# A change to a kernel

A Trainium2 kernel in raw Bass. Each change is traced through the code before it is run; then its result is given, and at the end why.

## The inputs

The reference program's inputs, by name, type and shape:

~~~text
L0_attn_x: float32 [4, 512, 128]
L0_attn_mask: int32 [4, 128]
L0_attn_Wq: float32 [128, 128]
L0_attn_bq: float32 [128]
L0_attn_Wk: float32 [128, 128]
L0_attn_bk: float32 [128]
L0_attn_Wv: float32 [128, 128]
L0_attn_bv: float32 [128]
L0_attn_Wo: float32 [128, 128]
L0_attn_bo: float32 [128]
L0_attn_embK: float32 [129, 8]
L0_attn_embV: float32 [129, 8]
L0_ffn_w_gate: float32 [352, 128]
L0_ffn_w_up: float32 [352, 128]
L0_ffn_w_down: float32 [128, 352]
~~~

## The kernel

This version passes the check below. Parts that the changes do not touch are left out, as marked.

~~~python
from contextlib import ExitStack
import concourse.bass as bass
from concourse import mybir
F32 = mybir.dt.float32
BF16 = mybir.dt.bfloat16
U32 = mybir.dt.uint32
ALU = mybir.AluOpType
ACT = mybir.ActivationFunctionType
AX = mybir.AxisListType
B, S, H = 4, 512, 128
NH, DK = 16, 8
MRP = 64
VOCAB = 2 * MRP + 1
F = 352
BLK = 16
P = 128
QT = S // P
UNITS = B * QT
HEADS = UNITS * NH
GRP = 4
GROUPS = HEADS // GRP
PAIRS = [(0, 0), (0, 1), (1, 0), (1, 1), (0, 2), (2, 0)]
ROWS = len(PAIRS) * DK
KCOLS = S + 3 * P
QKCOLS = S + KCOLS
HALF = 2 * P
WIN = 2 * P
AHEAD = 3
LRING = 4
PRING = 2 * NH
BRING = 4
DRING = 2
XT = 3 * P - 1
FCH = [(0, P), (P, P), (2 * P, F - 2 * P)]
LN_EPS = 1e-5
TINY = 1e-12
BELOW_ONE = 1.0 - 2.0 ** -24
ROUND = 0.75 * 2.0 ** 23
EXPONENT = 0x7F800000
BIG = 3.0e38
LAG_EXP, LAG_T, LAG_EV, LAG_PV = 1, 3, 4, 8
UNIT_JOBS = {"xq": 7, "gate": 8, "up": 10, "ht": 30, "down": 32, "pvt": 28, "at": 41, "wo": 47}
BATCH_JOBS = {"xn": 1, "q": 4, "v": 17, "k": 20}
RELV, RELV_SLOTS = 20, 12
RELV_STEPS = 16
W_SLOT = 3
TAIL = 52
SLOTS = HEADS - NH + TAIL
def due(n, offset):
    u, o = divmod(n - offset, NH)
    return u if o == 0 and 0 <= u < UNITS else None
def due_batch(n, offset):
    b, o = divmod(n - offset, QT * NH)
    return b + 1 if o == 0 and 0 <= b < B - 1 else None
def plan_jobs():
    jobs = [("wqk", -1), ("xn", 0), ("q", 0), ("k", 0), ("v", 0)]
    for n in range(SLOTS):
        if 0 <= n - W_SLOT < 3:
            jobs.append(("wffn", n - W_SLOT))
        jobs += [(name, due(n, at)) for name, at in UNIT_JOBS.items() if due(n, at) is not None]
        jobs += [(name, due_batch(n, at)) for name, at in BATCH_JOBS.items() if due_batch(n, at) is not None]
    return {job: i for i, job in enumerate(jobs)}
def build(nc, x, Wq, bq, Wk, bk, Wv, bv, Wo, bo, embK, embV, w_gate, w_up, w_down, out):
    JOB = plan_jobs()
    x_u = x.rearrange("b (t p) h -> (b t) p h", p=P)
    out_u = out.rearrange("b (t p) h -> (b t) p h", p=P)
    with ExitStack() as ctx:
        def sb(name, shape, dt=F32):
            return ctx.enter_context(nc.sbuf_tensor(name, shape, dt))
        def bank(name):
            return ctx.enter_context(nc.psum_tensor(name, [P, 512], F32))
        def sem(name):
            return ctx.enter_context(nc.semaphore(name))
        d_parts = nc.dram_tensor("d_parts", (2, 3, P, QKCOLS), BF16).ap()
        d_skew = nc.dram_tensor("d_skew", (BRING, GRP, P, WIN), F32).ap()
        d_embv = nc.dram_tensor("d_embv", (XT, DK), F32).ap()
        d_ends = nc.dram_tensor("d_ends", (2, NH, DK), F32).ap()
        d_table = nc.dram_tensor("d_table", (len(PAIRS), DK, P), BF16).ap()
# ... lines 79 to 81 left out
        own_row = sb("own_row", [P, GRP])
        wT = sb("wT", [P, 4, P])
        gate_up_w = sb("gate_up_w", [P, 2, F])
        down_w = sb("down_w", [P, 3, P])
        rel_k = sb("rel_k", [2 * ROWS, P], BF16)
        rel_vl = sb("rel_vl", [P, P * DK])
        rel_vr = sb("rel_vr", [P, P * DK])
        ends_col = sb("ends_col", [P, 2])
        bias_col = sb("bias_col", [P, 4])
        v_bias = sb("v_bias", [P, 3, P])
        bo_row = sb("bo_row", [P, P])
        eps = sb("eps", [P, 1])
        xn = sb("xn", [P, UNITS, P])
        xnT = sb("xnT", [P, S + MRP])
        qk32 = sb("qk32", [P, QKCOLS])
        qk_parts = sb("qk_parts", [P, 3, QKCOLS], BF16)
        q_st = sb("q_st", [2 * ROWS, 2, NH, HALF], BF16)
        k_st = sb("k_st", [2 * ROWS, 2, NH // 2, KCOLS], BF16)
        vv = sb("vv", [P, 2, 7, NH, DK + 1])
        d_rows = sb("d_rows", [P, DRING, GRP, P])
        steps = sb("steps", [P, GRP, P])
        win = sb("win", [P, BRING, GRP, WIN])
        lrow = sb("lrow", [P, LRING, S])
        mins = sb("mins", [P, 8, 4])
        pT = sb("pT", [P, PRING, QT, P])
        amax = sb("amax", [P, 2, F // BLK])
        qscale = sb("qscale", [P, 2, F // BLK])
        qrecip = sb("qrecip", [P, 2, F // BLK])
        t_a = sb("t_a", [P, F])
        t_b = sb("t_b", [P, F])
        xq = sb("xq", [P, P])
        xqT = sb("xqT", [P, P])
        f_e = sb("f_e", [P, F])
        f_g = sb("f_g", [P, F])
        hq = sb("hq", [P, F])
        hqT = sb("hqT", [P, 3, P])
        ffn_e = sb("ffn_e", [P, P])
        ffn_f = sb("ffn_f", [P, P])
        ffn_gate = sb("ffn_gate", [P, 2, P])
        pv_sb = sb("pv_sb", [P, 512])
        pv_q = sb("pv_q", [P, NH, DK])
        rinv = sb("rinv", [P, NH])
        relT = sb("relT", [P, NH, GRP, DK])
        att = sb("att", [P, P])
        attT = sb("attT", [P, P])
        x_end = sb("x_end", [P, P])
        y_end = sb("y_end", [P, 2, P])
        spare = pT[:, NH:PRING, :, :].rearrange("p a b c -> p (a b c)")
        WC = 6 * P + F
        w_in = spare[:, 0:WC]
        w_t = spare[:, WC:2 * WC]
        w_m = spare[:, 2 * WC:3 * WC]
        w_att = spare[:, 3 * WC:3 * WC + 4 * P].rearrange("p (a b) -> p a b", b=P)
        xs = spare[:, 4 * WC:4 * WC + UNITS * P].rearrange("p (u h) -> p u h", h=P)
        WB = WC // BLK
        at = 3 * WC + 4 * P
        w_amax = spare[:, at:at + WB]
        w_scale = spare[:, at + WB:at + 2 * WB]
        w_recip = spare[:, at + 2 * WB:at + 3 * WB]
        stats = spare[:, 4 * WC + UNITS * P:4 * WC + UNITS * P + 6 * UNITS].rearrange("p (u s) -> p u s", s=6)
        at = 4 * WC + UNITS * P + 6 * UNITS
        ends_v = spare[:, at:at + 2 * P].rearrange("p (e c) -> p e c", e=2)
        own_src = spare[:, at + 2 * P:at + 3 * P].rearrange("p (a b) -> p a b", b=32)
        et = spare[0:DK, at + 3 * P:at + 3 * P + VOCAB]
        et_d = spare[0:DK, at + 5 * P:at + 6 * P]
        at = at + 6 * P
        et_parts = spare[0:DK, at:at + 3 * P].bitcast(BF16).rearrange("d (a r) -> d a r", a=len(PAIRS))
        at = at + 3 * P
        mv = spare[:, at:at + 2 * UNITS].rearrange("p (u s) -> p u s", s=2)
        rstd = spare[:, at + 2 * UNITS:at + 4 * UNITS].rearrange("p (s u) -> p s u", s=2)
        assert at + 4 * UNITS <= NH * QT * P
        p_s = [bank(f"p_s{i}") for i in range(2)]
        p_t = [bank(f"p_t{i}") for i in range(2)]
        p_r = bank("p_r")
        p_pv = bank("p_pv")
        p_rv = bank("p_rv")
        p_m = bank("p_m")
# ... lines 159 to 209 left out
        t_t = sem("probs_transposed")
        a_t = sem("probs_copied")
        t_pv = sem("pv_group_done")
        t_rv = sem("rel_values_done")
        m_full = sem("job_written")
        m_free = sem("job_read")
        v_q = [sem("quant_x_vector_steps"), sem("quant_h_vector_steps")]
        g_q = [sem("quant_x_pool_steps"), sem("quant_h_pool_steps")]
        v_f = sem("silu_reciprocals")
        g_f = sem("silu_times_up")
        v_o = sem("output_silu_reciprocals")
        g_o = sem("output_gates")
        v_pv = sem("pv_copied")
        v_rel = sem("rel_values_transposed")
        g_att = sem("attention_steps")
        g_end = sem("end_steps")
        quant = [(xq[:, :], xqT[:, :], xq[:, :], P), (t_a[:, :], t_b[:, :], hq[:, :], F)]
        def job_full(eng, name, i):
            eng.wait_ge(m_full, JOB[(name, i)] + 1)
        def job_free(eng, name, i):
            if JOB[(name, i)]:
                eng.wait_ge(m_free, JOB[(name, i)])
        def window_pieces(qt):
            if qt == 0:
                return [(P, None, 320), (0, P, P), (448, MRP, MRP)]
            if qt == QT - 1:
                return [(0, None, 256), (448, None, 64), (256, 0, 192)]
            if qt == 1:
                return [(256, None, 256), (0, 0, 256)]
            return [(0, None, 2), (128, 0, 256)]
        pieces = [len(window_pieces(qt)) for qt in range(QT)]
        def acc_before(n):
            u, h = divmod(n, NH)
            return sum(pieces[v % QT] for v in range(u)) * NH + h * pieces[u % QT]
        def rel_needs(eng, n_group):
            hb = n_group * GRP // (2 * NH)
            eng.wait_ge(s_ql[hb % 2], 16 * 12 * (hb // 2 + 1))
        block = ctx.enter_context(nc.Block())
        @block.sync
        def _(sp):
# ... lines 250 to 274 left out
            def zero_background(i):
                sp.dma_start(d_skew[i].rearrange("g p c -> p g c"),
                             zeros[:, :].unsqueeze(1).to_broadcast([P, GRP, WIN])).then_inc(s_z, 16)
# ... lines 278 to 280 left out
            def write_q_parts(b):
                sp.wait_ge(vg_sub, 4 * b + 2)
                sp.wait_ge(a_cast, 2 * b + 2)
                if b >= 2:
                    sp.wait_ge(s_ql[0], 16 * 12 * (b - 1))
                    sp.wait_ge(s_ql[1], 16 * 12 * (b - 1))
                sp.dma_start(d_parts[b % 2].rearrange("a p c -> p a c")[:, :, 0:S],
                             qk_parts[:, :, 0:S]).then_inc(s_pq[b % 2], 16)
            def write_k_parts(b):
                sp.wait_ge(vg_sub, 4 * b + 4)
                sp.wait_ge(v_cast, 2 * b + 2)
                if b >= 2:
                    sp.wait_ge(s_kl[b % 2], 16 * 12 * (b // 2))
                sp.dma_start(d_parts[b % 2].rearrange("a p c -> p a c")[:, :, S:QKCOLS],
                             qk_parts[:, :, S:QKCOLS]).then_inc(s_pk[b % 2], 16)
            def load_k(b, i):
                if i == 0:
                    sp.wait_ge(s_pk[b % 2], 16 * (b // 2 + 1))
                    if b >= 2:
                        sp.wait_ge(t_s, NH * QT * (b - 1))
                e, g = divmod(i, len(PAIRS))
                r0, a = e * ROWS + g * DK, PAIRS[g][1]
                src = d_parts[b % 2, a].rearrange("(m e d) c -> e d m c", e=2, d=DK)[e, :, :, S:QKCOLS]
                sp.dma_start(k_st[r0:r0 + DK, b % 2, :, :], src).then_inc(s_kl[b % 2], 16)
            def load_q(hb, i):
                b = hb // 2
                if i == 0:
                    sp.wait_ge(s_pq[b % 2], 16 * (b // 2 + 1))
                    sp.wait_ge(g_qz, 1 if hb == 0 else 2)
                    if hb >= 2:
                        sp.wait_ge(t_s, 2 * NH * (hb - 1))
                e, g = divmod(i, len(PAIRS))
                r0, a = e * ROWS + g * DK, PAIRS[g][0]
                c0 = HALF * (hb % 2)
                src = d_parts[b % 2, a].rearrange("(m e d) c -> e d m c", e=2, d=DK)[e, :, :, c0:c0 + HALF]
                sp.dma_start(q_st[r0:r0 + DK, hb % 2, e::2, :], src).then_inc(s_ql[hb % 2], 16)
            def write_d(g):
                sp.wait_ge(g_d, 2 * (g + 1))
                if g < BRING:
                    sp.wait_ge(s_z, 16 * (g + 1))
                if g >= BRING:
                    sp.wait_ge(s_br[g % BRING], 16 * (g // BRING))
                dst = bass.AP(d_skew.tensor, d_skew.offset + (g % BRING) * GRP * P * WIN,
                              [[WIN + 1, P], [P * WIN, GRP], [1, P]])
                sp.dma_start(dst, d_rows[:, g % DRING, :, :]).then_inc(s_dw[g % BRING], 16)
            def load_window(g):
                sp.wait_ge(s_dw[g % BRING], 16 * (g // BRING + 1))
                if g >= BRING:
                    sp.wait_ge(v_l, GRP * (g - BRING + 1))
                sp.dma_start(win[:, g % BRING, :, :], d_skew[g % BRING].rearrange("g p c -> p g c"))\
                  .then_inc(s_br[g % BRING], 16)
# ... lines 332 to 338 left out
            for i in range(12):
                load_k(0, i)
            for g in range(AHEAD):
                write_d(g)
                if g + 1 < BRING:
# ... lines 344 to 352 left out
            for n in range(SLOTS):
                g = n // GRP + AHEAD
                if n % GRP == 2 and AHEAD < g <= GROUPS:
                    write_d(g - 1)
                if n % GRP == 0 and AHEAD + 1 < g <= GROUPS + 1:
                    load_window(g - 2)
                if due_batch(n, 12):
# ... lines 360 to 383 left out
        def _(pool):
# ... lines 385 to 403 left out
            def finish_weights():
                pool.wait_ge(v_w, 7)
                pool.tensor_tensor(w_t, w_t, w_m, ALU.subtract).then_inc(g_w, 1)
                pool.wait_ge(g_w, 1)
                pool.tensor_tensor(w_t.rearrange("p (b k) -> p b k", k=BLK), w_t.rearrange("p (b k) -> p b k", k=BLK),
                                   w_scale.unsqueeze(2).to_broadcast([P, WB, BLK]), ALU.mult).then_inc(g_w, 1)
            def split_first(b, name):
                cast, step, lo, hi = (a_cast, 0, 0, S) if name == "q" else (v_cast, 2, S, QKCOLS)
                pool.wait_ge(cast, 2 * b + 1)
                pool.tensor_tensor(qk32[:, lo:hi], qk32[:, lo:hi], qk_parts[:, 0, lo:hi], ALU.subtract).then_inc(vg_sub, 1)
            def split_second(b, name):
                cast, step, lo, hi = (a_cast, 0, 0, S) if name == "q" else (v_cast, 2, S, QKCOLS)
                pool.wait_ge(vg_sub, 4 * b + step + 1)
                pool.wait_ge(cast, 2 * b + 2)
                pool.tensor_tensor(qk_parts[:, 2, lo:hi], qk32[:, lo:hi], qk_parts[:, 1, lo:hi], ALU.subtract)\
                    .then_inc(vg_sub, 1)
            def quant_t(kind, u, src):
                t, _, _, width = quant[kind]
                nb = width // BLK
                pool.wait_ge(v_q[kind], 6 * u + 3)
                if u:
                    pool.wait_ge(g_q[kind], 3 * u)
                    if kind == 0:
                        pool.wait_ge(m_full, JOB[("xq", u - 1)] + 1)
                pool.tensor_tensor(t.rearrange("p (b k) -> p b k", k=BLK), src.rearrange("p (b k) -> p b k", k=BLK),
                                   qrecip[:, kind, 0:nb].unsqueeze(2).to_broadcast([P, nb, BLK]), ALU.mult)\
                    .then_inc(g_q[kind], 1)
            def finish_quant(kind, u):
                t, m, dst, width = quant[kind]
                nb = width // BLK
                pool.wait_ge(v_q[kind], 6 * (u + 1))
                if u and kind == 1:
                    pool.wait_ge(m_full, JOB[("ht", u - 1)] + 1)
                pool.tensor_tensor(t, t, m, ALU.subtract).then_inc(g_q[kind], 1)
                pool.wait_ge(g_q[kind], 3 * u + 2)
                pool.tensor_tensor(dst.rearrange("p (b k) -> p b k", k=BLK), t.rearrange("p (b k) -> p b k", k=BLK),
                                   qscale[:, kind, 0:nb].unsqueeze(2).to_broadcast([P, nb, BLK]), ALU.mult)\
                    .then_inc(g_q[kind], 1)
            def d_rows_of(g):
                pool.wait_ge(a_r, g + 1)
                if g:
                    pool.wait_ge(g_d, 2 * g)
                rows = d_rows[:, g % DRING, :, :]
                pool.tensor_tensor(steps[:, :, :], band[:, :].unsqueeze(1).to_broadcast([P, GRP, P]),
                                   rows[:, :, 0:1].to_broadcast([P, GRP, P]), ALU.mult).then_inc(g_d, 1)
                pool.wait_ge(g_d, 2 * g + 1)
                pool.tensor_tensor(rows, rows, steps[:, :, :], ALU.add).then_inc(g_d, 1)
            pool.wait_ge(g_band, 3)
            for g in range(AHEAD):
                d_rows_of(g)
            finish_weights()
            for n in range(SLOTS):
                if n % GRP == 1 and AHEAD <= n // GRP + AHEAD - 1 < GROUPS:
                    d_rows_of(n // GRP + AHEAD - 1)
                u = due(n, 3)
                if u is not None:
                    quant_t(0, u, xn[:, u, :])
                u = due(n, 6)
                if u is not None:
                    finish_quant(0, u)
                u = due(n, 13)
                if u is not None:
                    pool.wait_ge(v_f, 4 * u + 4)
                    pool.wait_ge(m_free, JOB[("up", u)] + 1)
                    pool.tensor_tensor(f_g[:, :], f_g[:, :], f_e[:, :], ALU.mult).then_inc(g_f, 1)
                u = due(n, 16)
                if u is not None:
                    quant_t(1, u, f_g[:, :])
                u = due(n, 20)
                if u is not None:
                    finish_quant(1, u)
                u = due(n, 42)
                if u is not None:
                    pool.wait_ge(v_o, 2 * u + 2)
                    if u >= 2:
                        pool.wait_ge(g_end, 2 * (u - 1))
                    pool.tensor_tensor(ffn_gate[:, u % 2, :], ffn_f[:, :], ffn_e[:, :], ALU.mult).then_inc(g_o, 1)
                v = due(n, 38)
                if v is not None:
                    pool.wait_ge(v_rel, v + 1)
                    if v == 0:
                        pool.wait_ge(v_const, 3)
                    pool.wait_ge(m_free, JOB[("pvt", v)] + 1)
                    own = own_row[:, :].unsqueeze(1).unsqueeze(3).to_broadcast([P, NH, GRP, DK])
                    pool.tensor_tensor(relT[:, :, :, :], relT[:, :, :, :], own, ALU.mult).then_inc(g_att, 1)
                    for i in range(GRP):
                        pool.wait_ge(g_att, 6 * v + 1 + i)
                        pool.tensor_tensor(pv_q[:, :, :], pv_q[:, :, :], relT[:, :, i, :], ALU.add).then_inc(g_att, 1)
                    pool.wait_ge(g_att, 6 * v + 5)
                    if v:
                        pool.wait_ge(m_full, JOB[("at", v - 1)] + 1)
                    pool.tensor_tensor(att[:, :].rearrange("p (h d) -> p h d", d=DK), pv_q[:, :, :],
                                       rinv[:, :].unsqueeze(2).to_broadcast([P, NH, DK]), ALU.mult).then_inc(g_att, 1)
                v = due(n, 49)
                if v is not None:
                    y = y_end[:, v % 2, :]
                    pool.wait_ge(m_free, JOB[("wo", v)] + 1)
                    pool.wait_ge(g_o, v + 1)
                    pool.tensor_tensor(y, y, ffn_gate[:, v % 2, :], ALU.mult).then_inc(g_end, 1)
                    pool.wait_ge(g_end, 2 * v + 1)
                    pool.wait_ge(s_xe, 16 * (v + 1))
                    pool.tensor_tensor(y, y, x_end[:, :], ALU.add).then_inc(g_end, 1)
                b = due_batch(n, BATCH_JOBS["q"] + 3)
                if b:
                    split_first(b, "q")
                b = due_batch(n, BATCH_JOBS["q"] + 7)
# ... lines 510 to 518 left out
        def _(act):
# ... lines 520 to 524 left out
            def copy_xnT(b):
                if b:
                    act.wait_ge(m_full, JOB[("v", b - 1)] + 1)
                    act.wait_ge(m_full, JOB[("k", b - 1)] + 1)
                job_full(act, "xn", b)
                act.activation(xnT[:, 0:S], p_m[:, :], ACT.Copy)
                act.activation(xnT[:, S:S + MRP], p_m[:, 0:MRP], ACT.Copy).then_inc(m_free, 1)
            def copy_q(b):
                if b:
                    act.wait_ge(vg_sub, 4 * b - 2)
                else:
                    act.wait_ge(s_bias, 16 * 2)
                job_full(act, "q", b)
                act.activation(qk32[:, 0:S], p_m[:, :], ACT.Identity, bias=bias_col[:, 0:1]).then_inc(m_free, 1)
            def copy_k(b):
                job_full(act, "k", b)
                if b:
                    act.wait_ge(vg_sub, 4 * b)
                else:
                    act.wait_ge(v_kb, 1)
                act.activation(qk32[:, S:S + 448], p_m[:, MRP:S], ACT.Identity, bias=bias_col[:, 3:4])
                act.activation(qk32[:, S + 448:2 * S], p_m[:, 0:MRP], ACT.Identity, bias=bias_col[:, 2:3])
                act.activation(qk32[:, 2 * S:QKCOLS], p_m[:, MRP:448], ACT.Identity, bias=bias_col[:, 2:3])\
                   .then_inc(m_free, 1)
            def cast_first(b):
                act.wait_ge(m_free, JOB[("q", b)] + 1)
                if b:
                    act.wait_ge(s_pq[(b - 1) % 2], 16 * ((b - 1) // 2 + 1))
                act.activation(qk_parts[:, 0, 0:S], qk32[:, 0:S], ACT.Copy).then_inc(a_cast, 1)
            def cast_second(b):
                act.wait_ge(vg_sub, 4 * b + 1)
                act.activation(qk_parts[:, 1, 0:S], qk32[:, 0:S], ACT.Copy).then_inc(a_cast, 1)
            def probs(n):
                act.wait_ge(v_l, n + 1)
                act.activation(lrow[:, n % LRING, :], lrow[:, n % LRING, :], ACT.Exp, bias=mins[:, n % 8, 3:4],
                               scale=-1.0).then_inc(a_p, 1)
            def copy_probs(n):
                act.wait_ge(t_t, n + 1)
                if n >= PRING:
                    act.wait_ge(t_pv, 2 * ((n - PRING) // GRP + 1))
                    act.wait_ge(t_rv, RELV_STEPS * ((n - PRING) // NH + 1))
                act.activation(pT[:, n % PRING, :, :].rearrange("p a b -> p (a b)"), p_t[n % 2][:, :], ACT.Copy)\
                   .then_inc(a_t, 1)
            def copy_rel(g):
                act.wait_ge(t_r, 2 * (g + 1))
                if g >= DRING:
                    act.wait_ge(s_dw[(g - DRING) % BRING], 16 * ((g - DRING) // BRING + 1))
                act.activation(d_rows[:, g % DRING, :, :].rearrange("p a b -> p (a b)"), p_r[:, :], ACT.Copy)\
                   .then_inc(a_r, 1)
            copy_xnT(0)
            copy_q(0)
            cast_first(0)
            cast_second(0)
            copy_k(0)
            act.wait_ge(v_ln, 9)
            act.activation(rstd[:, 0, QT:UNITS], mv[:, QT:UNITS, 1], ACT.Sqrt, bias=eps[:, 0:1]).then_inc(a_ln, 1)
            for g in range(AHEAD):
                copy_rel(g)
            def copy_weights(k):
                job_full(act, "wffn", k)
                if k < 2:
                    act.activation(gate_up_w[:, k, :], p_m[:, 0:F], ACT.Copy).then_inc(m_free, 1)
                else:
                    act.activation(down_w[:, 0:2, :].rearrange("p a b -> p (a b)"), p_m[:, 0:2 * P], ACT.Copy)
                    act.activation(down_w[0:96, 2, :], p_m[0:96, 2 * P:3 * P], ACT.Copy).then_inc(m_free, 1)
            for n in range(SLOTS):
                if 0 <= n - 1 - W_SLOT < 3:
                    copy_weights(n - 1 - W_SLOT)
                u = due(n, UNIT_JOBS["xq"] + 1)
                if u is not None:
                    job_full(act, "xq", u)
                    act.wait_ge(g_q[0], 3 * (u + 1))
                    act.activation(xqT[:, :], p_m[:, 0:P], ACT.Copy).then_inc(m_free, 1)
                u = due(n, UNIT_JOBS["gate"] + 1)
                if u is not None:
                    job_full(act, "gate", u)
                    if u:
                        act.wait_ge(g_q[1], 3 * u - 2)
                    act.activation(f_e[:, :], p_m[:, 0:F], ACT.Exp, scale=-1.0)
                    act.activation(f_g[:, :], p_m[:, 0:F], ACT.Copy).then_inc(m_free, 1)
                u = due(n, UNIT_JOBS["ht"] + 1)
                if u is not None:
                    job_full(act, "ht", u)
                    act.activation(hqT[:, 0:2, :].rearrange("p a b -> p (a b)"), p_m[:, 0:2 * P], ACT.Copy)
                    act.activation(hqT[0:96, 2, :], p_m[0:96, 2 * P:3 * P], ACT.Copy).then_inc(m_free, 1)
                u = due(n, UNIT_JOBS["down"] + 1)
                if u is not None:
                    job_full(act, "down", u)
                    if u:
                        act.wait_ge(g_o, u)
                    act.activation(ffn_e[:, :], p_m[:, 0:P], ACT.Exp, scale=-1.0)
                    act.activation(ffn_f[:, :], p_m[:, 0:P], ACT.Copy).then_inc(m_free, 1)
                b = due_batch(n, BATCH_JOBS["xn"] + 1)
                if b:
                    copy_xnT(b)
                b = due_batch(n, BATCH_JOBS["q"] + 1)
                if b:
                    copy_q(b)
                    cast_first(b)
                b = due_batch(n, BATCH_JOBS["q"] + 1 + 5)
                if b:
                    cast_second(b)
                b = due_batch(n, BATCH_JOBS["k"] + 1)
                if b:
                    copy_k(b)
                v = due(n, UNIT_JOBS["at"] + 1)
                if v is not None:
                    job_full(act, "at", v)
                    act.activation(attT[:, :], p_m[:, 0:P], ACT.Copy).then_inc(m_free, 1)
                if LAG_EXP <= n < HEADS + LAG_EXP:
                    probs(n - LAG_EXP)
                if LAG_EV <= n < HEADS + LAG_EV:
                    copy_probs(n - LAG_EV)
                if n % GRP == 0 and AHEAD <= n // GRP + AHEAD - 1 < GROUPS:
                    copy_rel(n // GRP + AHEAD - 1)
        @block.vector
        def _(dve):
            dve.memset(p_pv[:, :], 0.0).then_inc(v_const, 1)
            dve.memset(eps[:, :], LN_EPS).then_inc(v_const, 1)
            def ln_statistics(u0, u1, done):
                for u in range(u0, u1):
                    last = dve.bn_stats(stats[:, u, :], xs[:, u, :])
                last.then_inc(v_ln, 1)
                dve.wait_ge(v_ln, done + 1)
                for u in range(u0, u1):
                    last = dve.bn_aggr(mv[:, u, :], stats[:, u, :])
                last.then_inc(v_ln, 1)
            def ln_normalise(u0, u1, part, done):
                dve.wait_ge(a_ln, part)
                dve.reciprocal(rstd[:, 1, u0:u1], rstd[:, 0, u0:u1]).then_inc(v_ln, 1)
                dve.wait_ge(v_ln, done + 1)
                for u in range(u0, u1):
                    dve.tensor_scalar(xn[:, u, :], xs[:, u, :], mv[:, u, 0:1], rstd[:, 1, u:u + 1],
                                      ALU.subtract, ALU.mult).then_inc(v_ln, 1)
            dve.wait_ge(s_x[0], 16)
            ln_statistics(0, QT, 0)
            ln_normalise(0, QT, 1, 2)
            dve.wait_ge(s_end, 16)
            dve.wait_ge(s_bias, 16 * 2)
            dve.tensor_scalar(bias_col[:, 2:4], ends_col[:, :], bias_col[:, 1:2], None, ALU.add).then_inc(v_kb, 1)
            dve.wait_ge(s_et, 16)
            dve.tensor_scalar(et_d[:, :], et[:, 0:P], et[:, P:P + 1], None, ALU.subtract).then_inc(v_et, 1)
            dve.wait_ge(v_et, 1)
# ... lines 668 to 688 left out
            def cast_k_first(b):
                dve.wait_ge(m_free, JOB[("k", b)] + 1)
                if b:
                    dve.wait_ge(s_pk[(b - 1) % 2], 16 * ((b - 1) // 2 + 1))
                dve.tensor_copy(qk_parts[:, 0, S:QKCOLS], qk32[:, S:QKCOLS]).then_inc(v_cast, 1)
            def cast_k_second(b):
                dve.wait_ge(vg_sub, 4 * b + 3)
                dve.tensor_copy(qk_parts[:, 1, S:QKCOLS], qk32[:, S:QKCOLS]).then_inc(v_cast, 1)
# ... lines 697 to 708 left out
            def write_values(b):
                job_full(dve, "v", b)
                if b == 0:
                    dve.wait_ge(g_ones, 1)
                    dve.wait_ge(v_vb, 1)
                else:
                    dve.wait_ge(t_pv, 2 * GRP * QT * (b - 1))
                v4 = p_m[:, :].rearrange("p (t h d) -> p t h d", t=QT, d=DK)
                for t in range(QT - 1):
                    for e in range(2):
                        dve.tensor_tensor(vv[:, b % 2, 3 * e + t, :, 0:DK], v4[:, t],
                                          v_bias[:, e, :].rearrange("p (h d) -> p h d", d=DK), ALU.add)
                dve.tensor_tensor(vv[:, b % 2, 6, :, 0:DK], v4[:, QT - 1],
                                  v_bias[:, 2, :].rearrange("p (h d) -> p h d", d=DK), ALU.add)\
                   .then_inc(m_free, 1)
            def partial_rows(n):
                g, j = divmod(n, GRP)
                dve.wait_ge(t_s, n + 1)
                if j == 0:
                    dve.wait_ge(s_br[g % BRING], 16 * (g // BRING + 1))
                if n >= LRING:
                    dve.wait_ge(t_t, n - LRING + 1)
                tiles = p_s[n % 2][:, :].rearrange("p (t c) -> p t c", c=P)
                row_tiles = lrow[:, n % LRING, :].rearrange("p (t c) -> p t c", c=P)
                for i, (c, w, size) in enumerate(window_pieces(n // NH % QT)):
                    if size == 2:
                        src, dst = tiles[:, 0:QT:QT - 1, :], row_tiles[:, 0:QT:QT - 1, :]
                        rel = zeros[:, 0:2 * P].rearrange("p (t c) -> p t c", c=P)
                    else:
                        src, dst = p_s[n % 2][:, c:c + size], lrow[:, n % LRING, c:c + size]
                        rel = zeros[:, 0:1].to_broadcast([P, size]) if w is None else win[:, g % BRING, j, w:w + size]
                    dve.tensor_tensor_reduce(dst, src, rel, -1.0, BIG, ALU.add, ALU.min, mins[:, n % 8, i:i + 1])\
                       .then_inc(v_acc, 1)
            def row_minimum(n):
                dve.wait_ge(v_acc, acc_before(n + 1))
                dve.tensor_reduce(mins[:, n % 8, 3:4], mins[:, n % 8, 0:pieces[n // NH % QT]], AX.X, ALU.min)\
                   .then_inc(v_l, 1)
            def quant_max(kind, u, src):
                width = quant[kind][3]
                dve.tensor_reduce(amax[:, kind, 0:width // BLK], src.rearrange("p (b k) -> p b k", k=BLK), AX.X, ALU.max,
                                  apply_absolute_value=True).then_inc(v_q[kind], 1)
            def quant_scale(kind, u):
                nb = quant[kind][3] // BLK
                dve.wait_ge(v_q[kind], 6 * u + 1)
                if u:
                    dve.wait_ge(g_q[kind], 3 * u)
                dve.tensor_scalar(qscale[:, kind, 0:nb], amax[:, kind, 0:nb], 1.0 / 6.0, TINY, ALU.mult, ALU.max)\
                   .then_inc(v_q[kind], 1)
            def quant_recip(kind, u):
                nb = quant[kind][3] // BLK
                dve.wait_ge(v_q[kind], 6 * u + 2)
                dve.reciprocal(qrecip[:, kind, 0:nb], qscale[:, kind, 0:nb]).then_inc(v_q[kind], 1)
            def quant_exponent(kind, u):
                t, m, _, _ = quant[kind]
                dve.wait_ge(g_q[kind], 3 * u + 1)
                if kind == 0 and u:
                    dve.wait_ge(m_full, JOB[("up", u - 1)] + 1)
                dve.tensor_scalar(m.bitcast(U32), t.bitcast(U32), EXPONENT, None, ALU.bitwise_and).then_inc(v_q[kind], 1)
            def quant_m(kind, u):
                m = quant[kind][1]
                dve.wait_ge(v_q[kind], 6 * u + 4)
                dve.tensor_scalar(m, m, 1.0, ROUND, ALU.max, ALU.mult).then_inc(v_q[kind], 1)
            def quant_round(kind, u):
                t, m, _, _ = quant[kind]
                dve.wait_ge(v_q[kind], 6 * u + 5)
                dve.scalar_tensor_tensor(out=t, in0=t, scalar=BELOW_ONE, in1=m, op0=ALU.mult, op1=ALU.add)\
                   .then_inc(v_q[kind], 1)
# ... lines 776 to 796 left out
            for n in range(SLOTS):
                if n < HEADS:
                    partial_rows(n)
                u = due(n, 2)
# ... lines 801 to 815 left out
                if u is not None:
                    dve.wait_ge(m_free, JOB[("gate", u)] + 1)
                    dve.tensor_scalar(f_e[:, :], f_e[:, :], 1.0, None, ALU.add).then_inc(v_f, 1)
                u = due(n, 34)
                if u is not None:
                    dve.wait_ge(m_free, JOB[("down", u)] + 1)
                    dve.tensor_scalar(ffn_e[:, :], ffn_e[:, :], 1.0, None, ALU.add).then_inc(v_o, 1)
                v = due(n, UNIT_JOBS["wo"] + 1)
                if v is not None:
                    job_full(dve, "wo", v)
                    if v == 0:
                        dve.wait_ge(s_bo, 16)
                    if v >= 2:
                        dve.wait_ge(s_out[v % 2], 16 * (v // 2))
                    dve.tensor_tensor(y_end[:, v % 2, :], p_m[:, 0:P], bo_row[:, :], ALU.add).then_inc(m_free, 1)
                if n < HEADS:
                    row_minimum(n)
                for e, tab in enumerate((rel_vl, rel_vr)):
# ... lines 834 to 847 left out
                for i in range(3):
                    u = due(n, 10 + i)
                    if u is not None:
                        dve.wait_ge(v_f, 4 * u + 1)
                        third = f_e[:, i * F // 3:(i + 1) * F // 3]
                        dve.reciprocal(third, third).then_inc(v_f, 1)
                u = due(n, 11)
                if u is not None:
                    job_full(dve, "up", u)
                    dve.tensor_tensor(f_g[:, :], f_g[:, :], p_m[:, 0:F], ALU.mult).then_inc(m_free, 1)
                u = due(n, 14)
                if u is not None:
                    dve.wait_ge(g_f, u + 1)
                    quant_max(1, u, f_g[:, :])
                u = due(n, 15)
                if u is not None:
                    quant_recip(1, u)
                u = due(n, 17)
                if u is not None:
                    quant_m(1, u)
                u = due(n, 19)
                if u is not None:
                    quant_round(1, u)
                u = due(n, 40)
                if u is not None:
                    dve.wait_ge(v_o, 2 * u + 1)
                    dve.reciprocal(ffn_e[:, :], ffn_e[:, :]).then_inc(v_o, 1)
                v = due(n, RELV + RELV_SLOTS)
                if v is not None:
                    dve.wait_ge(t_rv, RELV_STEPS * (v + 1))
                    if v:
                        dve.wait_ge(g_att, 6 * v)
                    dve.transpose(relT[:, :, :, :].rearrange("p h i d -> p (h i d)"), p_rv[:, :]).then_inc(v_rel, 1)
                v = due(n, UNIT_JOBS["pvt"] + 1)
                if v is not None:
                    job_full(dve, "pvt", v)
                    pvt = p_m[:, :].rearrange("p (h d) -> p h d", d=32)
                    if v:
                        dve.wait_ge(g_att, 6 * v)
                    dve.reciprocal(rinv[:, :], pvt[:, :, DK])
                    dve.tensor_copy(pv_q[:, :, :], pvt[:, :, 0:DK]).then_inc(m_free, 1)
                v = due(n, 22)
                if v is not None:
                    dve.wait_ge(t_pv, 2 * GRP * (v + 1))
                    dve.tensor_copy(pv_sb[:, :], p_pv[:, :]).then_inc(v_pv, 1)
                b = due_batch(n, BATCH_JOBS["v"] + 1)
                if b:
                    write_values(b)
                b = due_batch(n, BATCH_JOBS["k"] + 2)
                if b:
                    cast_k_first(b)
                b = due_batch(n, BATCH_JOBS["k"] + 6)
                if b:
                    cast_k_second(b)
        @block.tensor
        def _(pe):
            def turn(dst, src, last=None):
                rows = src.shape[0]
                return pe.transpose(dst, src, ident[0:rows, 0:rows])
            pe.wait_ge(g_ident, 2)
            pe.wait_ge(s_w, 16 * 4)
            for i in range(4):
                last = turn(p_m[:, i * P:(i + 1) * P], w_att[:, i, :])
            last.then_inc(m_full, 1)
            def turn_weights(k):
                if k == 0:
                    pe.wait_ge(g_w, 2)
                job_free(pe, "wffn", k)
                for c, (r0, rn) in enumerate(FCH):
                    if k < 2:
                        last = turn(p_m[:, r0:r0 + rn], w_t[0:rn, (3 * k + c) * P:(3 * k + c + 1) * P])
                    else:
                        last = turn(p_m[0:rn, c * P:(c + 1) * P], w_t[:, 6 * P + r0:6 * P + r0 + rn])
                last.then_inc(m_full, 1)
            def turn_xn(b):
                job_free(pe, "xn", b)
                for t in range(QT):
                    pe.wait_ge(v_ln, QT * b + t + (7 if b else 4))
                    last = turn(p_m[:, t * P:(t + 1) * P], xn[:, QT * b + t, :])
                last.then_inc(m_full, 1)
            def project(name, b, w):
                job_free(pe, name, b)
                pe.matmul(p_m[:, :], wT[:, w, :], xnT[:, 0:S], start=True, stop=True).then_inc(m_full, 1)
            def project_v(b):
                job_free(pe, "v", b)
                for t in range(QT):
                    last = pe.matmul(p_m[:, t * P:(t + 1) * P], xnT[:, MRP + t * P:MRP + (t + 1) * P], wT[:, 2, :],
                                     start=True, stop=True)
                last.then_inc(m_full, 1)
            def stack(n):
                u, h = divmod(n, NH)
                return q_st[:, (u // 2) % 2, h, (u % 2) * P:(u % 2 + 1) * P]
            def rel_scores(g, half):
                if half == 0:
                    if g * GRP % (2 * NH) == 0:
                        rel_needs(pe, g)
                    if g:
                        pe.wait_ge(a_r, g)
                for j in (2 * half, 2 * half + 1):
                    last = pe.matmul(p_r[:, j * P:(j + 1) * P], stack(g * GRP + j), rel_k[:, :], start=True, stop=True)
                last.then_inc(t_r, 1)
            def scores(n):
                u, h = divmod(n, NH)
                b, qt = divmod(u, QT)
                if n % (QT * NH) == 0:
                    pe.wait_ge(s_kl[b % 2], 16 * 12 * (b // 2 + 1))
                if n >= 2:
                    pe.wait_ge(v_acc, acc_before(n - 1))
                left = P * qt
                if left:
                    pe.matmul(p_s[n % 2][:, 0:left], stack(n), k_st[:, b % 2, h // 2, S:S + left], start=True, stop=True)
                pe.matmul(p_s[n % 2][:, left:S], stack(n), k_st[:, b % 2, h // 2, left:S], start=True, stop=True)\
                  .then_inc(t_s, 1)
            def turn_probs(n):
                pe.wait_ge(a_p, n + 1)
                if n >= 2:
                    pe.wait_ge(a_t, n - 1)
                for t in range(QT):
                    last = turn(p_t[n % 2][:, t * P:(t + 1) * P], lrow[:, n % LRING, t * P:(t + 1) * P])
                last.then_inc(t_t, 1)
            def pv(g, half):
                u, gh = divmod(g, GRP)
                b, qt = divmod(u, QT)
                pe.wait_ge(a_t, GRP * (g + 1))
                if gh == 0 and qt == 0:
                    pe.wait_ge(m_free, JOB[("v", b)] + 1)
                if gh == 0 and u:
                    pe.wait_ge(v_pv, u)
                if g == 0:
                    pe.wait_ge(v_const, 1)
                for t in (2 * half, 2 * half + 1):
                    kind = 6 if t == QT - 1 else t if t < qt else 3 + t
                    for j in range(GRP):
                        h = GRP * gh + j
                        last = pe.matmul(p_pv[32 * j:32 * j + DK + 1, gh * P:(gh + 1) * P], vv[:, b % 2, kind, h, :],
                                         pT[:, (g * GRP + j) % PRING, t, :], start=(t == 0), stop=(t == QT - 1))
                last.then_inc(t_pv, 1)
            def rel_values(u, step):
                c8, side = divmod(step, 2)
                qt = u % QT
                s0 = u * NH % PRING
                if step == 0:
                    if u == 0:
                        pe.wait_ge(v_rt, 2)
                    else:
                        pe.wait_ge(v_rel, u)
                tab = (rel_vl, rel_vr)[side]
                tile = (qt - 1 + side) % QT
                lo, hi = 0, P
                if qt == 0 and side == 0:
                    lo = 64
                if qt == QT - 1 and side == 1:
                    hi = 64
                for j in range(GRP):
                    q0 = 32 * j + 4 * c8
                    t0 = (P - 4 - q0) * DK
                    dst = p_rv[32 * j:32 * (j + 1), :].rearrange("p (h q) -> p h q", q=32)[:, :, 4 * c8:4 * c8 + 4]
                    last = pe.matmul(dst, tab[lo:hi, t0:t0 + 4 * DK], pT[lo:hi, s0:s0 + NH, tile, q0:q0 + 4],
                                     start=(side == 0), stop=(side == 1))
                last.then_inc(t_rv, 1)
            turn_xn(0)
            project("q", 0, 0)
            pe.wait_ge(m_free, JOB[("xn", 0)] + 1)
            project("k", 0, 1)
            project_v(0)
            pe.wait_ge(s_etr, 16 * 2)
            for g in range(AHEAD):
                rel_scores(g, 0)
                rel_scores(g, 1)
            for n in range(SLOTS):
                if n < HEADS:
                    if n % GRP >= 2 and n // GRP + AHEAD < GROUPS:
                        rel_scores(n // GRP + AHEAD, n % GRP - 2)
                    scores(n)
                if LAG_T <= n < HEADS + LAG_T:
                    turn_probs(n - LAG_T)
                if n % GRP < 2 and LAG_PV <= n < HEADS + LAG_PV:
                    pv((n - LAG_PV) // GRP, n % GRP)
                for step in range(RELV_STEPS):
                    v = due(n, RELV + step * RELV_SLOTS // RELV_STEPS)
                    if v is not None:
                        rel_values(v, step)
                if 0 <= n - W_SLOT < 3:
                    turn_weights(n - W_SLOT)
                u = due(n, UNIT_JOBS["xq"])
                if u is not None:
                    pe.wait_ge(g_q[0], 3 * (u + 1))
                    job_free(pe, "xq", u)
                    turn(p_m[:, 0:P], xq[:, :]).then_inc(m_full, 1)
                for k, name in enumerate(("gate", "up")):
                    u = due(n, UNIT_JOBS[name])
                    if u is not None:
                        job_free(pe, name, u)
                        pe.matmul(p_m[:, 0:F], xqT[:, :], gate_up_w[:, k, :], start=True, stop=True).then_inc(m_full, 1)
                u = due(n, UNIT_JOBS["ht"])
                if u is not None:
                    pe.wait_ge(g_q[1], 3 * (u + 1))
                    job_free(pe, "ht", u)
                    for c, (r0, rn) in enumerate(FCH):
                        last = turn(p_m[0:rn, c * P:(c + 1) * P], hq[:, r0:r0 + rn])
                    last.then_inc(m_full, 1)
                u = due(n, UNIT_JOBS["down"])
                if u is not None:
                    job_free(pe, "down", u)
                    pe.wait_ge(m_free, JOB[("ht", u)] + 1)
                    for c, (r0, rn) in enumerate(FCH):
                        last = pe.matmul(p_m[:, 0:P], hqT[0:rn, c, :], down_w[0:rn, c, :],
                                         start=(c == 0), stop=(c == 2))
                    last.then_inc(m_full, 1)
                b = due_batch(n, BATCH_JOBS["xn"])
                if b:
# ... lines 1059 to 1066 left out
                if b:
                    project_v(b)
                v = due(n, UNIT_JOBS["pvt"])
                if v is not None:
                    pe.wait_ge(v_pv, v + 1)
                    job_free(pe, "pvt", v)
                    for g in range(GRP):
                        last = turn(p_m[:, g * P:(g + 1) * P], pv_sb[:, g * P:(g + 1) * P])
                    last.then_inc(m_full, 1)
                v = due(n, UNIT_JOBS["at"])
                if v is not None:
                    pe.wait_ge(g_att, 6 * (v + 1))
                    job_free(pe, "at", v)
                    turn(p_m[:, 0:P], att[:, :]).then_inc(m_full, 1)
                v = due(n, UNIT_JOBS["wo"])
                if v is not None:
                    job_free(pe, "wo", v)
                    pe.matmul(p_m[:, 0:P], attT[:, :], wT[:, 3, :], start=True, stop=True).then_inc(m_full, 1)
_INS = ["x", "Wq", "bq", "Wk", "bk", "Wv", "bv", "Wo", "bo", "embK", "embV"]
_FFN = ["w_gate", "w_up", "w_down"]
def kernel(**inputs):
# ... lines 1088 to 1093 left out
    for name in ["L0_attn_" + n for n in _INS] + ["L0_ffn_" + n for n in _FFN]:
        a = _np.ascontiguousarray(inputs[name])
        arrays[f"in_{name}"] = a
        args.append(nc.dram_tensor(f"in_{name}", a.shape, _mybir.dt.from_np(a.dtype), kind="ExternalInput").ap())
    args.append(nc.dram_tensor("out_0", (4, 512, 128), _mybir.dt.float32, kind="ExternalOutput").ap())
# ... lines 1099 to 1102 left out
~~~

## The check

Each version is built for the chip and then run in the instruction-level simulator with its race detector on. The run must end, and the outputs must be finite and agree with the reference within bounds. A version can fail by a data race, a semaphore race, a deadlock, NaN or inf, wrong values, a read of memory that it has not written, or a refusal by the build. The simulator fills memory that was never written with NaN and refuses most reads of bytes that still belong to an earlier tile. The race detector takes semaphore waits and drains, with what follows from them, as order. Queue order serves between TensorE's matmuls and transposes, except in the row-tile case below; on another engine it does not order a compute instruction's write after an earlier compute instruction's read, whatever the distance. It also counts as data races, when nothing orders them, two engines on one PSUM bank and 32-partition quadrant, reads included; two matmuls from different row tiles of one tiling mode into one bank and quadrant; and two Pool instructions in which different Q7 cores both read or both write the same 16 partitions, the cores being counted from each operand's start partition. A wait on an engine's compute instruction covers its earlier compute instructions. Most reads of SBUF or PSUM bytes last written under another tensor's name are refused, padding included.

## Change 1, to the kernel above

~~~diff
--- before.py
+++ after.py
@@ -26,7 +26,7 @@
 HALF = 2 * P
 WIN = 2 * P
 AHEAD = 3
-LRING = 4
+LRING = 6
 PRING = 2 * NH
 BRING = 4
 DRING = 2
@@ -38,10 +38,10 @@
 ROUND = 0.75 * 2.0 ** 23
 EXPONENT = 0x7F800000
 BIG = 3.0e38
-LAG_EXP, LAG_T, LAG_EV, LAG_PV = 1, 3, 4, 8
-UNIT_JOBS = {"xq": 7, "gate": 8, "up": 10, "ht": 30, "down": 32, "pvt": 28, "at": 41, "wo": 47}
+LAG_EXP, LAG_T, LAG_EV, LAG_PV = 1, 4, 5, 10
+UNIT_JOBS = {"xq": 7, "gate": 8, "up": 10, "ht": 22, "down": 32, "pvt": 28, "at": 41, "wo": 47}
 BATCH_JOBS = {"xn": 1, "q": 4, "v": 17, "k": 20}
-RELV, RELV_SLOTS = 20, 12
+RELV, RELV_SLOTS = 21, 12
 RELV_STEPS = 16
 W_SLOT = 3
 TAIL = 52
@@ -107,21 +107,20 @@
         amax = sb("amax", [P, 2, F // BLK])
         qscale = sb("qscale", [P, 2, F // BLK])
         qrecip = sb("qrecip", [P, 2, F // BLK])
-        t_a = sb("t_a", [P, F])
         t_b = sb("t_b", [P, F])
         xq = sb("xq", [P, P])
         xqT = sb("xqT", [P, P])
         f_e = sb("f_e", [P, F])
         f_g = sb("f_g", [P, F])
-        hq = sb("hq", [P, F])
+        t_a, hq = f_g, f_e
         hqT = sb("hqT", [P, 3, P])
         ffn_e = sb("ffn_e", [P, P])
         ffn_f = sb("ffn_f", [P, P])
         ffn_gate = sb("ffn_gate", [P, 2, P])
-        pv_sb = sb("pv_sb", [P, 512])
         pv_q = sb("pv_q", [P, NH, DK])
         rinv = sb("rinv", [P, NH])
         relT = sb("relT", [P, NH, GRP, DK])
+        pv_sb = relT[:, :, :, :].rearrange("p a b c -> p (a b c)")
         att = sb("att", [P, P])
         attT = sb("attT", [P, P])
         x_end = sb("x_end", [P, P])
@@ -432,8 +431,6 @@
                 t, m, dst, width = quant[kind]
                 nb = width // BLK
                 pool.wait_ge(v_q[kind], 6 * (u + 1))
-                if u and kind == 1:
-                    pool.wait_ge(m_full, JOB[("ht", u - 1)] + 1)
                 pool.tensor_tensor(t, t, m, ALU.subtract).then_inc(g_q[kind], 1)
                 pool.wait_ge(g_q[kind], 3 * u + 2)
                 pool.tensor_tensor(dst.rearrange("p (b k) -> p b k", k=BLK), t.rearrange("p (b k) -> p b k", k=BLK),
@@ -478,7 +475,7 @@
                     if u >= 2:
                         pool.wait_ge(g_end, 2 * (u - 1))
                     pool.tensor_tensor(ffn_gate[:, u % 2, :], ffn_f[:, :], ffn_e[:, :], ALU.mult).then_inc(g_o, 1)
-                v = due(n, 38)
+                v = due(n, 36)
                 if v is not None:
                     pool.wait_ge(v_rel, v + 1)
                     if v == 0:
@@ -599,7 +596,7 @@
                 if u is not None:
                     job_full(act, "gate", u)
                     if u:
-                        act.wait_ge(g_q[1], 3 * u - 2)
+                        act.wait_ge(g_q[1], 3 * u)
                     act.activation(f_e[:, :], p_m[:, 0:F], ACT.Exp, scale=-1.0)
                     act.activation(f_g[:, :], p_m[:, 0:F], ACT.Copy).then_inc(m_free, 1)
                 u = due(n, UNIT_JOBS["ht"] + 1)
@@ -635,8 +632,8 @@
                     probs(n - LAG_EXP)
                 if LAG_EV <= n < HEADS + LAG_EV:
                     copy_probs(n - LAG_EV)
-                if n % GRP == 0 and AHEAD <= n // GRP + AHEAD - 1 < GROUPS:
-                    copy_rel(n // GRP + AHEAD - 1)
+                if n % GRP == 3 and n // GRP + AHEAD < GROUPS:
+                    copy_rel(n // GRP + AHEAD)
         @block.vector
         def _(dve):
             dve.memset(p_pv[:, :], 0.0).then_inc(v_const, 1)
@@ -886,10 +883,12 @@
                         dve.wait_ge(g_att, 6 * v)
                     dve.reciprocal(rinv[:, :], pvt[:, :, DK])
                     dve.tensor_copy(pv_q[:, :, :], pvt[:, :, 0:DK]).then_inc(m_free, 1)
-                v = due(n, 22)
+                v = due(n, 24)
                 if v is not None:
                     dve.wait_ge(t_pv, 2 * GRP * (v + 1))
-                    dve.tensor_copy(pv_sb[:, :], p_pv[:, :]).then_inc(v_pv, 1)
+                    if v:
+                        dve.wait_ge(g_att, 6 * v)
+                    dve.tensor_copy(pv_sb, p_pv[:, :]).then_inc(v_pv, 1)
                 b = due_batch(n, BATCH_JOBS["v"] + 1)
                 if b:
                     write_values(b)
@@ -987,6 +986,7 @@
                 qt = u % QT
                 s0 = u * NH % PRING
                 if step == 0:
+                    pe.wait_ge(a_t, NH * (u + 1))
                     if u == 0:
                         pe.wait_ge(v_rt, 2)
                     else:
@@ -1016,13 +1016,14 @@
                 rel_scores(g, 1)
             for n in range(SLOTS):
                 if n < HEADS:
-                    if n % GRP >= 2 and n // GRP + AHEAD < GROUPS:
-                        rel_scores(n // GRP + AHEAD, n % GRP - 2)
+                    if n % GRP < 2 and n // GRP + AHEAD < GROUPS:
+                        rel_scores(n // GRP + AHEAD, n % GRP)
                     scores(n)
                 if LAG_T <= n < HEADS + LAG_T:
                     turn_probs(n - LAG_T)
-                if n % GRP < 2 and LAG_PV <= n < HEADS + LAG_PV:
-                    pv((n - LAG_PV) // GRP, n % GRP)
+                g, half = divmod(n - LAG_PV, GRP)
+                if 0 <= g < GROUPS and half < 2:
+                    pv(g, half)
                 for step in range(RELV_STEPS):
                     v = due(n, RELV + step * RELV_SLOTS // RELV_STEPS)
                     if v is not None:
~~~

### Trace

1. The diff, hunk by hunk.
- `LRING` 4→6: the `lrow` ring and its waits.
- `LAG_T` 3→4, `LAG_EV` 4→5, `LAG_PV` 8→10: `turn_probs`, `copy_probs`, `pv`. Job `ht` moves 30→22 (`p_m`, `m_full`, `m_free`). `RELV` 20→21.
- `t_a, hq = f_g, f_e`; `pv_sb` becomes a view of `relT`.
- `finish_quant` loses its `m_full` wait on `ht`.
- Pool's attention step moves 38→36.
- ACT's gate wait becomes `g_q[1] >= 3u`.
- `copy_rel` moves from n%4==0 to n%4==3, one group index later.
- The `pv_sb` copy moves 22→24 and gains `g_att >= 6v`.
- `rel_values` step 0 gains `a_t >= NH*(u+1)`.
- `rel_scores` moves from n%4 in {2,3} to {0,1}; `pv` is re-indexed through `divmod`.

2. `lrow` ring. `partial_rows(n)` for n>=6 waits `t_t >= n-5`, which is `turn_probs(n-6)`, on PE at slot n-2. At n=6 that is `t_t>=1`, from PE slot 4; at n=255 it is 250, from slot 253. `mins` has 8 slots: head n rewrites the slot that `probs(n-8)` read. `t_t>=n-5` follows `a_p>=n-5`, so `probs(n-6)` and earlier ACT instructions are complete. Both rings hold.

3. `p_t` and `pT`. `turn_probs(n)` at PE slot n+4 waits `a_t>=n-1`, the copy of head n-2 at ACT slot n+3. `copy_probs(32)` at ACT slot 37 waits `t_pv>=2` (pv(0,1), PE slot 11) and `t_rv>=16`. The last step of `rel_values(0)` is at slot 21+15*12//16=32, so that count is issued by then. No cycle.

4. `pv`. Group 0 runs at n=10 and 11, group 3 at 22 and 23, group 63 at 262 and 263; `SLOTS` is 256-16+52=292. Before n=10, `g` is negative and the guard drops it. Group g waits `a_t>=4(g+1)`, from ACT slot 4g+8.

5. Does `rel_values(u)`, now before `pv(4u+3)`, read heads not yet copied? Formerly pv at 16u+20 waited for all 16 heads before step 0. Now that pv is at 16u+22, while step 0 is at 16u+21. The added `pe.wait_ge(a_t, NH * (u + 1))` replaces the cover; head 16u+15 is copied at ACT slot 16u+20. Later steps follow the wait on the PE queue.

6. `p_pv` hand-over. DVE slot 16u+24 waits `t_pv>=8(u+1)`, from PE slot 16u+23. The next unit's pv at 16u+26 waits `v_pv>=u+1`. The bank thus has one engine at a time.

7. `pv_sb` inside `relT`: three writers and readers need order.
- Copy for v at 16v+24: Pool's reads of `relT` for v-1 end by `g_att>=6v`, which the new wait demands. Pool issues them at 16(v-1)+36=16v+20, before DVE's slot.
- PE reads it in `pvt` at 16v+28 after `v_pv>=v+1`.
- `dve.transpose` overwrites `relT` at 16v+33. Is PE's read finished? At 16v+29 DVE executed `job_full(dve, "pvt", v)`, and the DVE stream reaches the transpose after that wait. This also orders the transpose after DVE's own copy, through `v_pv` and `m_full`.

Both views belong to one named tensor, 16*4*8=512 columns, contiguous, so the transposes read 128-column slices legally.

8. Pool attention at 36. For v=0, n=36: `v_rel>=1` comes from DVE slot 33, and `m_free` of `pvt` from DVE slot 29. In the same slot (n%16==4) `finish_quant(1, 1)` comes first, needing `v_q[1]>=12` from DVE; the printed `quant_round` is at offset 19, DVE slot 35. DVE waits for this step's `g_att` only at slot 40. No loop.

9. `t_a` is `f_g`. `quant_t(1,u)` multiplies `f_g` in place. Its wait `v_q[1]>=6u+3` follows `quant_max`, which waited `g_f>=u+1`; Pool's own earlier write and DVE's read are both ordered. The exponent read and rounding stay on the `g_q`/`v_q` chain. Operands remain in SBUF, with U32 views over fp32 bytes.

10. `hq` is `f_e`. `finish_quant` writes `f_e` after `v_q[1]>=6(u+1)`, which follows `g_f>=u+1`, so Pool's read of `f_e` in the silu product is over. PE reads it in `ht` after `g_q[1]>=3(u+1)`. The next writer is ACT's Exp for u+1 at 16u+25. Is there a wait on PE's read? ACT at 16u+23 executes `job_full(act, "ht", u)`, earlier on its queue. The changed `g_q[1]>=3u` (in the later unit's count) covers Pool's last read of `f_g` and write of `f_e`. The removed wait is replaced by this chain: ht read → ACT → `m_free` gate → `v_f` → Pool → `v_q` → `finish_quant`.

11. `p_m` job order. Mod 16 the unit jobs sit at 7, 8, 10, 6, 0, 12, 9, 15: distinct. `plan_jobs` and PE both place `ht` by `UNIT_JOBS`. At n=22, `ht(0)` follows `k` (n=20), which ACT reads at slot 21. `xq(1)` at n=23 waits for `ht(0)` freed by ACT slot 23, whose copy comes before `probs` there. `hqT` is rewritten at 16u+39 after ACT waited for `down(u)` at 16u+33. `down` still waits `m_free` of `ht`. Every job serialises on the previous free, so `m_free` has no competing increments.

12. `rel_scores` and `copy_rel`. n=0,1: `rel_scores(3, ·)` waits `a_r>=3`, given by ACT's prologue. n=3: `copy_rel(3)` waits `t_r>=8` and write_d(1). n=4: `rel_scores(4,0)` waits `a_r>=4`. n=5: Pool `d_rows_of(3)`. Last: n=240,241 give group 63, copied at 243, Pool at 245. No group is skipped or duplicated. `copy_rel(g)` at slot 4g-9 waits for write_d(g-2), SP slot 4g-14; that needs Pool slot 4g-15. No cycle shows.

13. Query loads. `rel_needs` now comes at n=20, 52, 84... instead of 22, 54. The SP slots of `load_q` are in left-out lines. With PE held at 52, ACT can still finish slot 51 with `copy_rel(15)`, so Pool slot 53 and SP's write_d at slot 54 go through. Only a load issued still later could lock. The printed lines show none.

14. `spare` lies in `pT` heads 16 to 31. `copy_probs(16)` now runs at ACT slot 21, one later, after `t_t>=17`; PE has then passed more work, so no earlier order is lost.

15. Space per partition: `lrow` grows 2*512*4=4096 B; `t_a`, `hq` and `pv_sb` give back 1408+1408+2048=4864 B. Net shrink 768 B.

16. Weighing: each alias and moved stage has an ordering line. The riskiest new access is the transpose over `pv_sb` in `relT`, closed by `job_full(dve, "pvt", v)` four slots earlier; next is ACT's write of `f_e` over `hq`, closed by `job_full(act, "ht", u)`. The residue is the hidden load schedule. The forecast is a pass.

Verdict before the run: it passes the check (chance of passing: 87 in 100).

### Result

The version passed the check.

## Why change 1 passed

A near version failed with a data race:

~~~text
RaceCondition: Single-core race (core 0)
READ(pT) without proper synchronization with prior op WRITE(pT) which is Activation instruction #736, but this READ is only synchronized with Activation instructions through #735.
Prior Instruction I-3751 : ACT Activation wait:S[rel_values_done]>=224 out=[dt.float32@pT_set+15360:[[16384, 128], [1, 512]]] in=[dt.float32@p_t0_set:[[512, 128], [1, 512]], 0, 1, 0] func=ActivationFunctionType.Copy  update:S[probs_copied]++1
[cut]
~~~

From that version to this one:

~~~diff
--- before.py
+++ after.py
@@ -987,4 +987,5 @@
                 s0 = u * NH % PRING
                 if step == 0:
+                    pe.wait_ge(a_t, NH * (u + 1))
                     if u == 0:
                         pe.wait_ge(v_rt, 2)
~~~

The weakest place is `rel_values` reading sixteen heads of `pT`, because the change moves `pv` of a unit's last group to slot 16u+22, after step 0 at 16u+21. In the kernel before the change, both fell in slot 16u+20, with `pv` first, and its `pe.wait_ge(a_t, GRP * (g + 1))` covered every head.

Without the added line, units 0 to 14 are covered by accident: `turn_probs(16u+17)` in the same slot waits `a_t >= 16u+16`. Unit 15 has no such follower. Its last `turn_probs` is head 255 at slot 259, waiting `a_t >= 254`, which covers heads 0 to 253.

The message fits. `rel_values_done >= 224` puts the head in 240 to 255, and offset 15360 is ring slot 30, so the writer is `copy_probs(254)`. The reader is not named; it is likely `rel_values(15)`, since `pv` carries its own wait. "Only synchronized ... through #735" matches head 253.

`pe.wait_ge(a_t, NH * (u + 1))` demands 256 there, covering heads 254 and 255. The deciding rule comes from the check and the message: an Activation write and a TensorE read need a semaphore wait. The Trainium skill's overview likewise says engines synchronize only through semaphores.

On a chip. No chip run of this version is shown, and a pass in the simulator leaves that open.

The trace in hindsight. The forecast was right. Step 5 decided it: step 0 at 16u+21 precedes `pv` at 16u+22, and the added `a_t` wait restores the cover. It did not work out that only unit 15 lacks any other cover. 

Steps 13 and 14 leaned on left-out lines, the `load_q` schedule and the uses of `spare`. The pass settles that neither fails in the simulator. It also settles there the aliases of steps 7, 9 and 10, `pv_sb` on `relT`, `t_a` on `f_g` and `hq` on `f_e`.

To carry over. When stage lags change so that one reader overtakes another whose wait used to cover it, check the last unit separately: the waits of following units that cover the middle trips do not exist there.
